# A change to a kernel

A Trainium2 kernel in raw Bass. Each change is traced through the code before it is run; then its result is given, and at the end why.

## The inputs

From the reference program:

~~~python
kernel_name = 'mk_flamingo_gated_d1_seqx_r4_7b8cae'
~~~

The reference program's inputs, by name, type and shape:

~~~text
x: float32 [4, 512, 512]
ctx_1024: float32 [4, 512, 256]
g_xattn: float32 [1]
g_ffn: float32 [1]
L0_xattn_Wq: float32 [128, 256]
L0_xattn_bq: float32 [128]
L0_xattn_Wk: float32 [128, 256]
L0_xattn_bk: float32 [128]
L0_ffn_weight: float32 [512, 512]
L0_ffn_gamma: float32 [512]
L0_ffn_beta: float32 [512]
L0_ffn_ln_weight: float32 [512]
L0_ffn_ln_bias: float32 [512]
~~~

## The kernel

This version passes the check below. Parts that the changes do not touch are left out, as marked.

~~~python
import concourse.bass as bass
from concourse import mybir
from contextlib import ExitStack
def flamingo_block_kernel(nc, x, x_t, ctx_t, g_xattn, g_ffn, wq_t, bq, wk_t, bk,
                          weight_t, gamma, beta, ln_weight, ln_bias_t, out):
    f32 = mybir.dt.float32
    f32r = mybir.dt.float32r
    ALU = mybir.AluOpType
    ACT = mybir.ActivationFunctionType
    AX = mybir.AxisListType
    P = 128
    B, L, N = x.shape
    C = ctx_t.shape[1]
    D = wq_t.shape[1]
    T = L // P
    KN = N // P
    KC = C // P
    EPS = 1e-5
    WARM = 7
    HALF = T // 2
    es = ExitStack()
    with es:
        def sb(name, shape, dt=f32):
            return es.enter_context(nc.sbuf_tensor(name, shape, dt))
        def pb(name, shape):
            return es.enter_context(nc.psum_tensor(name, shape, f32))
        def sem(name):
            return es.enter_context(nc.semaphore(name))
# ... lines 29 to 42 left out
        lnb_col = sb("lnb_col", [P, KN])
        lnb = sb("lnb", [P, KN, P], f32r)
        gates = sb("gates", [P, 2])
        tanh_g = sb("tanh_g", [P, 2])
        w_maxes = sb("w_maxes", [P, KN])
        w_max = sb("w_max", [P, 1])
        w_scale = sb("w_scale", [P, 1])
# ... lines 50 to 55 left out
        x_sb = sb("x_sb", [P, T, N])
# ... lines 57 to 70 left out
        mv1 = sb("mv1", [P, T, 2])
        unread = sb("unread", [P, 2, N])
        neg_mean1 = sb("neg_mean1", [P, T])
        sq_sum1 = sb("sq_sum1", [P, T])
        var1 = sb("var1", [P, T])
        rstd1 = sb("rstd1", [P, T])
        y_scale = sb("y_scale", [P, T])
        y_bias = sb("y_bias", [P, T])
        st2 = sb("st2", [P, T, 6])
        mv2 = sb("mv2", [P, T, 2])
        var2 = sb("var2", [P, T])
        rstd2 = sb("rstd2", [P, T])
        x1 = sb("x1", [P, T, N])
        zw = sb("zw", [P, T, N])
# ... lines 85 to 89 left out
        ps_y = [pb(f"ps_y{i}", [P, L]) for i in range(2)]
# ... lines 91 to 95 left out
        gates_in = sem("gates_in")
# ... lines 97 to 100 left out
        x_in = [sem(f"x_in{t}") for t in range(T)]
        xt_in = [sem(f"xt_in{t}") for t in range(T)]
        out_stored = [sem(f"out_stored{t}") for t in range(T)]
        ident_done = sem("ident_done")
        tanh_done = sem("tanh_done")
# ... lines 106 to 110 left out
        lnb_done = sem("lnb_done")
# ... lines 112 to 136 left out
        mean1_done = sem("mean1_done")
        square1_done = sem("square1_done")
        var1_done = sem("var1_done")
        scale1_done = sem("scale1_done")
        x_biased = sem("x_biased")
        later_zeroed = sem("later_zeroed")
        rstd1_done = sem("rstd1_done")
        ln1_done = sem("ln1_done")
        x1_done = sem("x1_done")
        stat1 = sem("stat1")
        stat2 = sem("stat2")
        rstd2_done = sem("rstd2_done")
        zw_done = sem("zw_done")
        x1b_done = sem("x1b_done")
        out_done = sem("out_done")
        last_out_done = sem("last_out_done")
        last_stored = sem("last_stored")
        STAT2 = 2 * T + 2
        block = es.enter_context(nc.Block())
        score_first = (ps_score[0], ps_score[1], ps_turn[0], ps_turn[1])
        prob_first = (ps_score[0], ps_score[1], ps_ffn[0], ps_y[1])
# ... lines 158 to 160 left out
        half_bank = (ps_ffn[T % 2], ps_score[0])
        def is_first(b):
            return b == 0
        def prob_bank(b, t):
            return (prob_first if is_first(b) else prob_later)[t]
        def score_bank(b, t):
            return score_first[t] if is_first(b) else ps_score[t % 2]
        @block.sync
        def _(sp):
            def load_ctx(b):
                for k in range(KC):
                    sp.dma_start(ctx_sb[:, b, k, :], ctx_t[b, k * P:(k + 1) * P, :]).then_inc(ctx_in[b][k], 16)
            def load_xt(b, t):
                sp.dma_start(xt_raw[:, t, :, :], x_t[b, t, :, :, :]).then_inc(xt_in[t], 16)
            def load_x(b, t):
                sp.dma_start(x_sb[:, t, :], x[b, t * P:(t + 1) * P, :]).then_inc(x_in[t], 16)
            def store(b, t):
                sp.wait_ge(out_done, T * b + t + 1)
                sp.dma_start(out[b, t * P:(t + 1) * P, :], x1[:, t, :]).then_inc(out_stored[t], 16)
            for t in range(T):
                sp.sem_inc(out_stored[t], 16)
            sp.dma_start(wq_sb[:, :, :], wq_t.rearrange("(k p) d -> p k d", p=P)).then_inc(wq_in, 16)
            load_ctx(0)
            sp.dma_start(wk_sb[:, :, :], wk_t.rearrange("(k p) d -> p k d", p=P)).then_inc(wk_in, 16)
            load_ctx(1)
            for b in range(2, B):
                load_ctx(b)
            for t in range(T):
                load_x(0, t)
            for t in range(T):
                load_xt(0, t)
            for k in range(KN):
# ... lines 193 to 196 left out
            def load_next(b, t):
                sp.wait_ge(x1_done, T * b + t + 1)
                load_x(b + 1, t)
                sp.wait_ge(xt_lo_done, T * b + t + 1)
                load_xt(b + 1, t)
# ... lines 202 to 231 left out
        def _(pe):
            def project(b, j):
                if proj_bank[b] is ps_turn:
                    pe.wait_ge(exp_done, T)
                bank = proj_bank[b][j]
                if b == 0 or (b, j) == (1, 0):
                    for k in range(KC):
                        if j == 0:
                            pe.wait_ge(ctx_in[b][k], 16)
                        mm = pe.matmul(bank[:, :], (wq_sb, wk_sb)[j][:, k, :], ctx_sb[:, b, k, :],
                                       start=(k == 0), stop=(k == KC - 1))
                    mm.then_inc(proj_ready, 1)
                    return
                w_hi, w_lo = ((wq_hi, wq_lo), (wk_hi, wk_lo))[j]
                i = b - 1
                pe.wait_ge(w_lo_done, 2)
                pe.wait_ge(ctx_hi_done[i], 1)
                for n, (lhs, rhs) in enumerate(((w_hi, ctx_hi), (w_lo, ctx_hi), (w_hi, ctx_lo))):
                    if n == 2:
                        pe.wait_ge(ctx_lo_done, i + 1)
                    for k in range(KC):
                        mm = pe.matmul(bank[:, :], lhs[:, k, :], rhs[:, i, k, :],
                                       start=(n == 0 and k == 0), stop=(n == 2 and k == KC - 1))
                mm.then_inc(proj_ready, 1)
            def scores(b, t):
                if t == 0:
                    pe.wait_ge(proj_lo, 2 * (b + 1))
                if not is_first(b) and t >= 2:
                    pe.wait_ge(exp_done, T * b + t - 1)
                for i, (lhs, rhs) in enumerate(((q_hi, k_hi), (q_hi, k_lo), (q_lo, k_hi))):
                    mm = pe.matmul(score_bank(b, t)[:, :], lhs[:, b, t * P:(t + 1) * P], rhs[:, b, :],
                                   start=(i == 0), stop=(i == 2))
                mm.then_inc(score_ready, 1)
            def turn(bank, src, ready):
                for k in range(KN):
                    mm = pe.transpose(bank[:, k * P:(k + 1) * P], src[:, k * P:(k + 1) * P], ident[:, :])
                mm.then_inc(ready, 1)
            def turn_prob(b, t):
                pe.wait_ge(prob_done, T * b + t + 1)
                if is_first(b):
                    if t >= 2:
                        pe.wait_ge(proj_lo, (5, 4)[t - 2])
                elif t < 2:
                    pe.wait_ge(exp_done, T * b + t + 3)
                else:
                    pe.wait_ge(x1_done, T * (b - 1) + t + 1)
                turn(prob_bank(b, t), prob[:, t, :], pt_ready)
            def turn_ffn(b, t):
                pe.wait_ge(zw_done, T * b + t + 1)
                turn(ps_turn[t % 2], zw[:, t, :], zt_ready)
            def attend(b, t):
# ... lines 283 to 285 left out
                        pe.wait_ge(pt_lo_done, T * b + 3)
                pe.wait_ge(xt_hi_done, T * b + t + 1)
                if t >= 2:
                    pe.wait_ge(x1_done, T * b + t - 1)
                for i, (lhs, rhs) in enumerate(((xt_hi, pt_hi), (xt_lo, pt_hi), (xt_hi, pt_lo))):
                    if i == 1:
                        pe.wait_ge(xt_lo_done, T * b + t + 1)
# ... lines 293 to 298 left out
            def feed(b, t):
                pe.wait_ge(zt_hi_done, T * b + t + 1)
                pe.wait_ge(ffn_evac, T * b + max(t, 1))
                if is_first(b) and t == 1:
                    pe.wait_ge(scale_done, 1)
                for i, lhs in enumerate((zt_hi, zt_lo)):
                    if i == 1:
                        pe.wait_ge(zt_lo_done, T * b + t + 1)
                    for k in range(KN):
                        mm = pe.matmul(ps_ffn[(t + 1) % 2][:, :], lhs[:, t % 2, k, :], w_sign[:, k, :],
                                       start=(k == 0 and i == 0), stop=(k == KN - 1 and i == 1))
                mm.then_inc(ffn_ready, 1)
            def spread_max():
                pe.wait_ge(wmax_done, KN + 1)
                pe.wait_ge(ffn_evac, 1)
                pe.transpose(ps_ffn[0][:, :P], w_max[:, 0:1].broadcast_to([P, P]), ident[:, :])\
                  .then_inc(max_spread, 1)
            def back(b):
                scores(b + 1, 0)
                attend(b, 1)
                scores(b + 1, 1)
                turn_ffn(b, 0)
                attend(b, 2)
                turn_ffn(b, 1)
                scores(b + 1, 2)
                scores(b + 1, 3)
                if is_first(b):
                    spread_max()
                feed(b, 0)
                attend(b, 3)
                turn_ffn(b, 2)
                turn_prob(b + 1, 0)
                turn_prob(b + 1, 1)
                turn_prob(b + 1, 2)
                feed(b, 1)
                turn_prob(b + 1, 3)
                feed(b, 2)
                turn_ffn(b, 3)
                attend(b + 1, 0)
                feed(b, 3)
# ... lines 339 to 363 left out
            project(0, 0)
            pe.wait_ge(wk_in, 16)
            project(0, 1)
            for t in range(T):
                scores(0, t)
            project(1, 0)
            project(1, 1)
            project(2, 0)
            project(2, 1)
# ... lines 373 to 380 left out
            pe.wait_ge(sign_done, 1)
            pe.wait_ge(lnb_done, 2)
            for k in range(KN):
                mm = pe.matmul(ps_ffn[0][:, :], lnb[:, k, :], w_sign[:, k, :],
# ... lines 385 to 390 left out
        def _(act):
            act.wait_ge(half_done, 1)
            nc.scalar.activation(table_in[:, :], neg_half[:, :], ACT.Tanh).then_inc(table_done, 1)
            act.wait_ge(table_done, 1)
            act.dma_start(bqk[:, 0:1], bq.rearrange("(p a) -> p a", a=1)).then_inc(bias_in, 16)
            act.dma_start(bqk[:, 1:2], bk.rearrange("(p a) -> p a", a=1)).then_inc(bias_in, 16)
            act.dma_start(gates[:, 0:1], g_xattn.rearrange("(a n) -> a n", a=1).broadcast_to([P, 1]))\
               .then_inc(gates_in, 16)
            act.dma_start(gates[:, 1:2], g_ffn.rearrange("(a n) -> a n", a=1).broadcast_to([P, 1]))\
               .then_inc(gates_in, 16)
            act.dma_start(lnb_col[:, :], ln_bias_t[:, :]).then_inc(gates_in, 16)
            def round_qk(b, j):
                dst = (q_hi, k_hi)[j][:, b, :]
                act.wait_ge(proj_ready, 2 * b + j + 1)
                nc.scalar.activation(dst, proj_bank[b][j][:, :], ACT.Identity,
                                     bias=bqk[:, j:j + 1]).then_inc(proj_hi, 1)
            def round_ctx(b):
                for k in range(KC):
                    act.wait_ge(ctx_in[b][k], 16)
                nc.scalar.activation(ctx_hi[:, b - 1, :, :], ctx_sb[:, b, :, :], ACT.Copy)\
                         .then_inc(ctx_hi_done[b - 1], 1)
            def exps(b, t):
                act.wait_ge(max_done, T * b + t + 1)
                nc.scalar.activation(prob[:, t, :], score_bank(b, t)[:, :], ACT.Exp,
                                     bias=neg_max[:, t:t + 1], accum_out=row_sum[:, t:t + 1])\
                         .then_inc(exp_done, 1)
            def normalise(b, t):
                act.wait_ge(inv_done, T * b + t + 1)
                nc.scalar.activation(prob[:, t, :], prob[:, t, :], ACT.Copy,
                                     scale=row_inv[:, t:t + 1]).then_inc(prob_done, 1)
            def split_xt(b, t):
                act.wait_ge(xt_in[t], 16 * (b + 1))
                act.wait_ge(y_ready, T * (b - 1) + t + 1)
                nc.scalar.activation(xt_hi[:, t, :, :], xt_raw[:, t, :, :], ACT.Copy)\
                         .then_inc(xt_hi_done, 1)
            def stats_x(b, t):
                act.wait_ge(x_in[t], 16 * (b + 1))
                nc.scalar.activation(unread[:, 0, :], x_sb[:, t, :], ACT.Copy, scale=-1.0 / N,
                                     accum_out=neg_mean1[:, t:t + 1]).then_inc(mean1_done, 1)
                act.wait_ge(mean1_done, HALF * (b - 1) + t + 1)
                if t > 0:
                    act.wait_ge(square1_done, HALF * (b - 1) + t)
                nc.scalar.activation(unread[:, 1, :], x_sb[:, t, :], ACT.Square, bias=neg_mean1[:, t:t + 1],
                                     accum_out=sq_sum1[:, t:t + 1]).then_inc(square1_done, 1)
            def bias_x(b):
                act.wait_ge(ln1_done, 2 * b + 1)
                for t in range(T):
                    nc.scalar.activation(x_sb[:, t, :], x_sb[:, t, :], ACT.Identity,
                                         bias=y_bias[:, t:t + 1]).then_inc(x_biased, 1)
            def turned_prob_hi(b, t):
                act.wait_ge(pt_ready, T * b + t + 1)
                nc.scalar.activation(pt_hi[:, :, t * P:(t + 1) * P],
                                     prob_bank(b, t)[:, :].rearrange("p (k m) -> p k m", k=KN), ACT.Copy)\
                         .then_inc(pt_hi_done, 1)
            def turned_ffn_hi(b, t):
                act.wait_ge(zt_ready, T * b + t + 1)
                nc.scalar.activation(zt_hi[:, t % 2, :, :],
                                     ps_turn[t % 2][:, :].rearrange("p (k m) -> p k m", k=KN), ACT.Copy)\
                         .then_inc(zt_hi_done, 1)
            def back(b):
                exps(b + 1, 0)
                stats_x(b + 1, 0)
                exps(b + 1, 1)
                normalise(b + 1, 0)
                turned_ffn_hi(b, 0)
                normalise(b + 1, 1)
                turned_ffn_hi(b, 1)
                exps(b + 1, 2)
                exps(b + 1, 3)
                normalise(b + 1, 2)
                normalise(b + 1, 3)
                split_xt(b + 1, 0)
                turned_ffn_hi(b, 2)
                turned_prob_hi(b + 1, 0)
                turned_prob_hi(b + 1, 1)
                turned_prob_hi(b + 1, 2)
                stats_x(b + 1, 1)
                turned_prob_hi(b + 1, 3)
                split_xt(b + 1, 1)
                split_xt(b + 1, 2)
                turned_ffn_hi(b, 3)
                split_xt(b + 1, 3)
                bias_x(b + 1)
            for arrived, w, hi in ((wq_in, wq_sb, wq_hi), (wk_in, wk_sb, wk_hi)):
                act.wait_ge(arrived, 16)
                nc.scalar.activation(hi[:, :, :], w[:, :, :], ACT.Copy).then_inc(w_hi_done, 1)
            act.wait_ge(bias_in, 16 * 2)
            round_qk(0, 0)
            round_qk(0, 1)
            exps(0, 0)
            round_ctx(2)
            exps(0, 1)
            exps(0, 2)
            round_qk(1, 0)
            exps(0, 3)
            act.wait_ge(gates_in, 16 * 3)
            nc.scalar.activation(tanh_g[:, :], gates[:, :], ACT.Tanh).then_inc(tanh_done, 1)
            nc.scalar.activation(lnb[:, :, :P // 2], lnb_col[:, :].unsqueeze(2).broadcast_to([P, KN, P // 2]),
                                 ACT.Copy).then_inc(lnb_done, 1)
            round_qk(1, 1)
            normalise(0, 0)
            normalise(0, 1)
# ... lines 493 to 499 left out
            for k in range(KN):
                act.wait_ge(w_in[k], 16)
            nc.scalar.activation(w_sign[:, :, :], w_raw[:, :, :], ACT.Sign).then_inc(sign_done, 1)
            round_qk(3, 1)
            bias_x(0)
            act.wait_ge(xt_hi_done, HALF)
            for t in range(HALF, T):
                act.wait_ge(xt_in[t], 16)
                nc.scalar.activation(xt_hi[:, t, :, :], xt_raw[:, t, :, :], ACT.Copy).then_inc(xt_hi_done, 1)
            act.wait_ge(rows_in, 48)
            nc.scalar.activation(shift[:, :], shift[:, :], ACT.Copy, scale=tanh_g[:, 1:2])\
                     .then_inc(shift_done, 1)
            act.wait_ge(ffn_ready, 1)
            nc.scalar.activation(shift_h[:, :], ps_ffn[0][:, :], ACT.Copy).then_inc(ffn_evac, 1)
            for b in range(B - 1):
                back(b)
            for t in range(T):
                turned_ffn_hi(B - 1, t)
        @block.vector
        def _(dve):
            def row_max(b, t):
                dve.wait_ge(score_ready, T * b + t + 1)
                nc.vector.tensor_reduce(neg_max[:, t:t + 1], score_bank(b, t)[:, :], AX.X, ALU.max,
                                        negate=True).then_inc(max_done, 1)
            def invert(b, t):
                dve.wait_ge(exp_done, T * b + t + 1)
                nc.vector.reciprocal(row_inv[:, t:t + 1], row_sum[:, t:t + 1]).then_inc(inv_done, 1)
            def rest_qk(b, j):
                dst = (q_lo, k_lo)[j][:, b, :]
                hi = (q_hi, k_hi)[j][:, b, :]
                dve.wait_ge(proj_hi, 2 * b + j + 1)
                nc.vector.scalar_tensor_tensor(out=dst, in0=proj_bank[b][j][:, :], scalar=bqk[:, j:j + 1],
                                               in1=hi.bitcast(f32), op0=ALU.add, op1=ALU.subtract)\
                         .then_inc(proj_lo, 1)
            def round_ctx(b):
                for k in range(KC):
                    dve.wait_ge(ctx_in[b][k], 16)
                nc.vector.tensor_copy(ctx_hi[:, b - 1, :, :], ctx_sb[:, b, :, :]).then_inc(ctx_hi_done[b - 1], 1)
            def stats_x(b, tiles):
                for t in tiles:
                    dve.wait_ge(x_in[t], 16 * (b + 1))
                    nc.vector.bn_stats(st1[:, t, :], x_sb[:, t, :]).then_inc(stat1, 1)
                dve.drain()
                for t in tiles:
                    nc.vector.bn_aggr(mv1[:, t, :], st1[:, t, :]).then_inc(stat1, 1)
            def var_x(b):
                first = is_first(b)
                cols = slice(0 if first else HALF, T)
                if not first:
                    dve.wait_ge(square1_done, HALF * b)
                    nc.vector.tensor_scalar(var1[:, :HALF], sq_sum1[:, :HALF], 1.0 / N, EPS,
                                            ALU.mult, ALU.add).then_inc(var1_done, 1)
                dve.wait_ge(stat1, 2 * T + 2 * HALF * b)
                nc.vector.tensor_scalar(var1[:, cols], mv1[:, cols, 1], EPS, None, ALU.add)\
                         .then_inc(var1_done, 1)
            def scale_x(b):
                first = is_first(b)
                cols = slice(0 if first else HALF, T)
                dve.wait_ge(rstd1_done, b + 1)
                nc.vector.tensor_scalar(y_scale[:, :], rstd1[:, :], tanh_g[:, 0:1], None, ALU.mult)\
                         .then_inc(scale1_done, 1)
                dve.wait_ge(scale1_done, b + 1)
                if not first:
                    nc.vector.tensor_tensor(y_bias[:, :HALF], neg_mean1[:, :HALF], y_scale[:, :HALF],
                                            ALU.mult).then_inc(ln1_done, 1)
                nc.vector.scalar_tensor_tensor(out=y_bias[:, cols], in0=mv1[:, cols, 0], scalar=-1.0,
                                               in1=y_scale[:, cols], op0=ALU.mult, op1=ALU.mult)\
                         .then_inc(ln1_done, 1)
            def add_y(b, t):
                dve.wait_ge(out_stored[t], 16 * (b + 1))
                dve.wait_ge(x_biased, T * b + t + 1)
                dve.wait_ge(y_ready, T * b + t + 1)
                nc.vector.scalar_tensor_tensor(out=x1[:, t, :], in0=ps_y[t % 2][:, :],
                                               scalar=y_scale[:, t:t + 1], in1=x_sb[:, t, :],
                                               op0=ALU.mult, op1=ALU.add).then_inc(x1_done, 1)
            def mean_x1(b, t):
                dve.wait_ge(x1_done, T * b + t + 1)
                nc.vector.bn_stats(st2[:, t, :], x1[:, t, :]).then_inc(stat2, 1)
                dve.drain()
                nc.vector.bn_aggr(mv2[:, t, :], st2[:, t, :]).then_inc(stat2, 1)
            def centre(b, t):
                dve.wait_ge(stat2, STAT2 * b + 2 * t + 2 + t // HALF)
                nc.vector.scalar_tensor_tensor(out=zw[:, t, :], in0=x1[:, t, :], scalar=mv2[:, t, 0:1],
                                               in1=ln_w[:, :], op0=ALU.subtract, op1=ALU.mult)\
                         .then_inc(zw_done, 1)
            def var_both(b, half):
                cols = slice(half * HALF, (half + 1) * HALF)
                nc.vector.tensor_scalar(var2[:, cols], mv2[:, cols, 1], 1.0 + EPS, EPS * EPS,
                                        ALU.mult, ALU.add).then_inc(stat2, 1)
            def turned_prob_lo(b, t):
                dve.wait_ge(pt_hi_done, T * b + t + 1)
                cols = slice(t * P, (t + 1) * P)
                nc.vector.tensor_tensor(pt_lo[:, :, cols], prob_bank(b, t)[:, :].rearrange("p (k m) -> p k m", k=KN),
                                        pt_hi[:, :, cols].bitcast(f32), ALU.subtract).then_inc(pt_lo_done, 1)
            def turned_ffn_lo(b, t):
                dve.wait_ge(zt_hi_done, T * b + t + 1)
                nc.vector.tensor_tensor(zt_lo[:, t % 2, :, :],
                                        ps_turn[t % 2][:, :].rearrange("p (k m) -> p k m", k=KN),
                                        zt_hi[:, t % 2, :, :].bitcast(f32), ALU.subtract).then_inc(zt_lo_done, 1)
            def scale_ffn(b, t):
                dve.wait_ge(ffn_ready, 1 + T * b + t + 1)
                if b == 0 and t == 0:
                    dve.wait_ge(gain_done, 1)
                if t % HALF == 0:
                    dve.wait_ge(rstd2_done, 2 * b + t // HALF + 1)
                if t >= 2:
                    dve.wait_ge(out_done, T * b + t - 1)
                nc.vector.scalar_tensor_tensor(out=ffn[:, t % 2, :], in0=ps_ffn[(t + 1) % 2][:, :],
                                               scalar=rstd2[:, t:t + 1], in1=gain[:, :],
                                               op0=ALU.mult, op1=ALU.mult).then_inc(ffn_evac, 1)
            def back(b):
                row_max(b + 1, 0)
                if is_first(b):
                    weight_max(2)
                else:
                    mean_x1(b, 0)
                    centre(b, 0)
                add_y(b, 1)
                invert(b + 1, 0)
                row_max(b + 1, 1)
                mean_x1(b, 1)
                centre(b, 1)
                invert(b + 1, 1)
                var_both(b, 0)
                if is_first(b):
                    weight_max(3)
                    dve.wait_ge(wmax_done, KN)
                    nc.vector.tensor_reduce(w_max[:, :], w_maxes[:, :], AX.X, ALU.max).then_inc(wmax_done, 1)
                turned_ffn_lo(b, 0)
                add_y(b, 2)
                row_max(b + 1, 2)
                turned_ffn_lo(b, 1)
                row_max(b + 1, 3)
                if is_first(b):
                    dve.wait_ge(max_spread, 1)
                    nc.vector.tensor_reduce(w_scale[:, :], ps_ffn[0][:, :P], AX.X, ALU.max).then_inc(scale_done, 1)
                mean_x1(b, 2)
                invert(b + 1, 2)
                centre(b, 2)
                invert(b + 1, 3)
                stats_x(b + 1, (2,))
                add_y(b, 3)
                mean_x1(b, 3)
                turned_ffn_lo(b, 2)
                scale_ffn(b, 0)
                turned_prob_lo(b + 1, 0)
                centre(b, 3)
                var_both(b, 1)
                turned_prob_lo(b + 1, 1)
                turned_prob_lo(b + 1, 2)
                turned_prob_lo(b + 1, 3)
                stats_x(b + 1, (3,))
                var_x(b + 1)
                scale_ffn(b, 1)
                turned_ffn_lo(b, 3)
                scale_x(b + 1)
                scale_ffn(b, 2)
                add_y(b + 1, 0)
                scale_ffn(b, 3)
            def weight_max(k):
                dve.wait_ge(w_in[k], 16)
                nc.vector.tensor_reduce(w_maxes[:, k:k + 1], w_raw[:, k, :], AX.X, ALU.max,
                                        apply_absolute_value=True).then_inc(wmax_done, 1)
            def last(b):
                mean_x1(b, 0)
                centre(b, 0)
                add_y(b, 1)
                mean_x1(b, 1)
                centre(b, 1)
                var_both(b, 0)
                add_y(b, 2)
                turned_ffn_lo(b, 0)
                mean_x1(b, 2)
                centre(b, 2)
                add_y(b, 3)
                turned_ffn_lo(b, 1)
                mean_x1(b, 3)
                centre(b, 3)
                var_both(b, 1)
                scale_ffn(b, 0)
                turned_ffn_lo(b, 2)
                scale_ffn(b, 1)
# ... lines 682 to 689 left out
                for h, cols in enumerate(halves):
                    dve.wait_ge(ffn_ready, 1 + T * b + t + 1 + h)
                    nc.vector.scalar_tensor_tensor(out=ffn[:, 2, cols], in0=half_bank[h][:, cols],
                                                   scalar=rstd2[:, t:t + 1], in1=gain[:, cols],
                                                   op0=ALU.mult, op1=ALU.mult).then_inc(ffn_evac, 1)
                dve.wait_ge(x1b_done, T * b + t + 1)
                for h, cols in enumerate(halves):
                    dve.wait_ge(ffn_evac, 1 + T * b + t + 1 + h)
                    nc.vector.tensor_tensor(x1[:, t, cols], x1[:, t, cols], ffn[:, 2, cols], ALU.add)\
                             .then_inc(last_out_done, 1)
            nc.vector.memset(q_lo[:, B - 1, :].bitcast(f32), 0.0).then_inc(later_zeroed, 1)
            for j, (w, hi, lo) in enumerate(((wq_sb, wq_hi, wq_lo), (wk_sb, wk_hi, wk_lo))):
                dve.wait_ge(w_hi_done, j + 1)
                nc.vector.tensor_tensor(lo[:, :, :], w[:, :, :], hi[:, :, :].bitcast(f32), ALU.subtract)\
                         .then_inc(w_lo_done, 1)
            dve.wait_ge(bias_in, 16 * 2)
            rest_qk(0, 0)
            rest_qk(0, 1)
            round_ctx(1)
            for t in range(T):
                row_max(0, t)
            round_ctx(3)
            stats_x(0, (0,))
            stats_x(0, (1,))
            stats_x(0, (2,))
            for t in range(3):
                invert(0, t)
            invert(0, 3)
            rest_qk(1, 0)
            rest_qk(1, 1)
            stats_x(0, (3,))
            var_x(0)
            rest_qk(2, 0)
            weight_max(0)
            rest_qk(2, 1)
            for t in range(T):
                turned_prob_lo(0, t)
            dve.wait_ge(tanh_done, 1)
            scale_x(0)
            rest_qk(3, 0)
            rest_qk(3, 1)
            add_y(0, 0)
# ... lines 732 to 739 left out
        def _(pool):
            def split_xt(b, t):
                pool.wait_ge(xt_hi_done, T * b + t + 1)
                nc.gpsimd.tensor_tensor(xt_lo[:, t, :, :], xt_raw[:, t, :, :],
                                        xt_hi[:, t, :, :].bitcast(f32), ALU.subtract).then_inc(xt_lo_done, 1)
            def rest_ctx(b):
                pool.wait_ge(ctx_hi_done[b - 1], 1)
                nc.gpsimd.tensor_tensor(ctx_lo[:, b - 1, :, :], ctx_sb[:, b, :, :],
                                        ctx_hi[:, b - 1, :, :].bitcast(f32), ALU.subtract)\
                         .then_inc(ctx_lo_done, 1)
            def add_shift(b, t):
                pool.wait_ge(zw_done, T * b + t + 1)
                nc.gpsimd.tensor_tensor(x1[:, t, :], x1[:, t, :], shift[:, :], ALU.add).then_inc(x1b_done, 1)
            def add_ffn(b, t):
                pool.wait_ge(ffn_evac, 1 + T * b + t + 1)
                pool.wait_ge(x1b_done, T * b + t + 1)
                nc.gpsimd.tensor_tensor(x1[:, t, :], x1[:, t, :], ffn[:, t % 2, :], ALU.add)\
                         .then_inc(out_done, 1)
            def power1(b):
                pool.wait_ge(var1_done, 2 * b + 1)
                nc.gpsimd.tensor_tensor(rstd1[:, :], var1[:, :], neg_half[:, :], ALU.pow)\
                         .then_inc(rstd1_done, 1)
            def power2(b, half):
                pool.wait_ge(stat2, STAT2 * b + (half + 1) * (2 * HALF + 1))
                cols = slice(half * HALF, (half + 1) * HALF)
                nc.gpsimd.tensor_tensor(rstd2[:, cols], var2[:, cols], neg_half[:, cols], ALU.pow)\
                         .then_inc(rstd2_done, 1)
            def back(b):
                add_shift(b, 0)
                add_shift(b, 1)
                if b > 0:
                    power2(b, 0)
                split_xt(b + 1, 0)
                add_shift(b, 2)
                add_ffn(b, 0)
                add_shift(b, 3)
                power2(b, 1)
                power1(b + 1)
                split_xt(b + 1, 1)
                add_ffn(b, 1)
                split_xt(b + 1, 2)
                add_ffn(b, 2)
                split_xt(b + 1, 3)
                add_ffn(b, 3)
            def last(b):
                add_shift(b, 0)
                add_shift(b, 1)
                power2(b, 0)
                add_shift(b, 2)
                power2(b, 1)
                add_ffn(b, 0)
                add_ffn(b, 1)
                add_shift(b, 3)
            nc.gpsimd.memset(neg_half[:, :], -0.5).then_inc(half_done, 1)
            nc.gpsimd.memset(q_hi[:, B - 1, :].bitcast(f32), 0.0).then_inc(later_zeroed, 1)
            nc.gpsimd.memset(ident[:, :], 0.0).then_inc(ident_done, 1)
            pool.wait_ge(ident_done, 1)
            nc.gpsimd.affine_select(out=ident[:, :], in_=ident[:, :], compare_op=ALU.not_equal, fill=1.0,
                                    base=0, pattern=[[-1, P]], channel_multiplier=1).then_inc(ident_done, 1)
            rest_ctx(1)
            rest_ctx(2)
            pool.wait_ge(lnb_done, 1)
            nc.gpsimd.tensor_tensor(lnb[:, :, P // 2:], lnb_col[:, :].unsqueeze(2).broadcast_to([P, KN, P // 2]),
                                    lnb[:, :, :P // 2].bitcast(f32), ALU.subtract).then_inc(lnb_done, 1)
            rest_ctx(3)
            for t in range(HALF):
                pool.wait_ge(xt_in[t], 16)
                nc.gpsimd.tensor_copy(xt_hi[:, t, :, :], xt_raw[:, t, :, :]).then_inc(xt_hi_done, 1)
                split_xt(0, t)
                if t == 0:
                    pool.wait_ge(half_done, 1)
                    power1(0)
            for t in range(HALF, T):
                split_xt(0, t)
            pool.wait_ge(ffn_evac, 1)
            pool.wait_ge(swap_in, 32)
            nc.gpsimd.tensor_tensor(shift_h[:, :], shift_h[:, :], h_swap[:, :], ALU.add).then_inc(shift_done, 1)
            power2(0, 0)
            pool.wait_ge(scale_done, 1)
            pool.wait_ge(tanh_done, 1)
            nc.gpsimd.tensor_tensor(w_scale[:, :], w_scale[:, :], tanh_g[:, 1:2], ALU.mult)\
                     .then_inc(scale_done, 1)
            pool.wait_ge(rows_in, 48)
            pool.wait_ge(scale_done, 2)
            nc.gpsimd.tensor_tensor(gain[:, :], gain[:, :], w_scale[:, 0:1].broadcast_to([P, N]), ALU.mult)\
                     .then_inc(gain_done, 1)
            pool.wait_ge(gain_done, 1)
            pool.wait_ge(shift_done, 2)
            nc.gpsimd.tensor_tensor(shift_h[:, :], shift_h[:, :], gain[:, :], ALU.mult).then_inc(shift_done, 1)
            pool.wait_ge(shift_done, 3)
            nc.gpsimd.tensor_tensor(shift[:, :], shift[:, :], shift_h[:, :], ALU.add).then_inc(shift_done, 1)
            pool.wait_ge(shift_done, 4)
            for b in range(B - 1):
                back(b)
            last(B - 1)
def kernel(x, ctx_1024, g_xattn, g_ffn, L0_xattn_Wq, L0_xattn_bq, L0_xattn_Wk, L0_xattn_bk,
# ... lines 836 to 841 left out
    B, L, N = x.shape
    P = 128
# ... lines 844 to 862 left out
    for name, a in feeds.items():
        a = _np.ascontiguousarray(a)
        arrays[f"in_{name}_dram"] = a
        args.append(nc.dram_tensor(f"in_{name}_dram", a.shape, _mybir.dt.from_np(a.dtype),
                                   kind="ExternalInput").ap())
    out = nc.dram_tensor("out_dram", (B, L, N), _mybir.dt.from_np(x.dtype), kind="ExternalOutput").ap()
# ... lines 869 to 872 left out
~~~

## The check

Each version is built for the chip and then run in the instruction-level simulator with its race detector on. The run must end, and the outputs must be finite and agree with the reference within bounds. A version can fail by a data race, a semaphore race, a deadlock, NaN or inf, wrong values, a read of memory that it has not written, or a refusal by the build. The simulator fills memory that was never written with NaN and refuses most reads of bytes that still belong to an earlier tile.

## Change 1, to the kernel above

~~~diff
--- before.py
+++ after.py
@@ -43,7 +43,7 @@
         lnb_col = sb("lnb_col", [P, KN])
         lnb = sb("lnb", [P, KN, P], f32r)
         gates = sb("gates", [P, 2])
-        tanh_g = sb("tanh_g", [P, 2])
+        tanh_g = sb("tanh_g", [P, 3])
         w_maxes = sb("w_maxes", [P, KN])
         w_max = sb("w_max", [P, 1])
         w_scale = sb("w_scale", [P, 1])
@@ -75,6 +75,7 @@
         var1 = sb("var1", [P, T])
         rstd1 = sb("rstd1", [P, T])
         y_scale = sb("y_scale", [P, T])
+        y_back = sb("y_back", [P, T])
         y_bias = sb("y_bias", [P, T])
         st2 = sb("st2", [P, T, 6])
         mv2 = sb("mv2", [P, T, 2])
@@ -137,10 +138,11 @@
         mean1_done = sem("mean1_done")
         square1_done = sem("square1_done")
         var1_done = sem("var1_done")
+        power1_done = sem("power1_done")
         scale1_done = sem("scale1_done")
-        x_biased = sem("x_biased")
+        x1_moved = sem("x1_moved")
         later_zeroed = sem("later_zeroed")
-        rstd1_done = sem("rstd1_done")
+        var2_done = sem("var2_done")
         ln1_done = sem("ln1_done")
         x1_done = sem("x1_done")
         stat1 = sem("stat1")
@@ -151,7 +153,7 @@
         out_done = sem("out_done")
         last_out_done = sem("last_out_done")
         last_stored = sem("last_stored")
-        STAT2 = 2 * T + 2
+        STAT2 = 2 * T
         block = es.enter_context(nc.Block())
         score_first = (ps_score[0], ps_score[1], ps_turn[0], ps_turn[1])
         prob_first = (ps_score[0], ps_score[1], ps_ffn[0], ps_y[1])
@@ -183,10 +185,10 @@
             load_ctx(0)
             sp.dma_start(wk_sb[:, :, :], wk_t.rearrange("(k p) d -> p k d", p=P)).then_inc(wk_in, 16)
             load_ctx(1)
+            for t in range(T):
+                load_x(0, t)
             for b in range(2, B):
                 load_ctx(b)
-            for t in range(T):
-                load_x(0, t)
             for t in range(T):
                 load_xt(0, t)
             for k in range(KN):
@@ -274,7 +276,7 @@
                 elif t < 2:
                     pe.wait_ge(exp_done, T * b + t + 3)
                 else:
-                    pe.wait_ge(x1_done, T * (b - 1) + t + 1)
+                    pe.wait_ge(x1_moved, T * (b - 1) + t + 1)
                 turn(prob_bank(b, t), prob[:, t, :], pt_ready)
             def turn_ffn(b, t):
                 pe.wait_ge(zw_done, T * b + t + 1)
@@ -286,7 +288,7 @@
                         pe.wait_ge(pt_lo_done, T * b + 3)
                 pe.wait_ge(xt_hi_done, T * b + t + 1)
                 if t >= 2:
-                    pe.wait_ge(x1_done, T * b + t - 1)
+                    pe.wait_ge(x1_moved, T * b + t - 1)
                 for i, (lhs, rhs) in enumerate(((xt_hi, pt_hi), (xt_lo, pt_hi), (xt_hi, pt_lo))):
                     if i == 1:
                         pe.wait_ge(xt_lo_done, T * b + t + 1)
@@ -364,9 +366,9 @@
             project(0, 0)
             pe.wait_ge(wk_in, 16)
             project(0, 1)
+            project(1, 0)
             for t in range(T):
                 scores(0, t)
-            project(1, 0)
             project(1, 1)
             project(2, 0)
             project(2, 1)
@@ -432,11 +434,12 @@
                     act.wait_ge(square1_done, HALF * (b - 1) + t)
                 nc.scalar.activation(unread[:, 1, :], x_sb[:, t, :], ACT.Square, bias=neg_mean1[:, t:t + 1],
                                      accum_out=sq_sum1[:, t:t + 1]).then_inc(square1_done, 1)
-            def bias_x(b):
-                act.wait_ge(ln1_done, 2 * b + 1)
-                for t in range(T):
-                    nc.scalar.activation(x_sb[:, t, :], x_sb[:, t, :], ACT.Identity,
-                                         bias=y_bias[:, t:t + 1]).then_inc(x_biased, 1)
+            def move_x1(b, t):
+                act.wait_ge(zw_done, T * b + t + 1)
+                act.wait_ge(ln1_done, 2 * (b + 1))
+                act.wait_ge(out_stored[t], 16 * (b + 1))
+                nc.scalar.activation(x1[:, t, :], ps_y[t % 2][:, :], ACT.Identity,
+                                     bias=y_bias[:, t:t + 1]).then_inc(x1_moved, 1)
             def turned_prob_hi(b, t):
                 act.wait_ge(pt_ready, T * b + t + 1)
                 nc.scalar.activation(pt_hi[:, :, t * P:(t + 1) * P],
@@ -448,8 +451,10 @@
                                      ps_turn[t % 2][:, :].rearrange("p (k m) -> p k m", k=KN), ACT.Copy)\
                          .then_inc(zt_hi_done, 1)
             def back(b):
+                move_x1(b, 0)
                 exps(b + 1, 0)
                 stats_x(b + 1, 0)
+                move_x1(b, 1)
                 exps(b + 1, 1)
                 normalise(b + 1, 0)
                 turned_ffn_hi(b, 0)
@@ -457,11 +462,13 @@
                 turned_ffn_hi(b, 1)
                 exps(b + 1, 2)
                 exps(b + 1, 3)
+                move_x1(b, 2)
                 normalise(b + 1, 2)
                 normalise(b + 1, 3)
                 split_xt(b + 1, 0)
                 turned_ffn_hi(b, 2)
                 turned_prob_hi(b + 1, 0)
+                move_x1(b, 3)
                 turned_prob_hi(b + 1, 1)
                 turned_prob_hi(b + 1, 2)
                 stats_x(b + 1, 1)
@@ -470,23 +477,23 @@
                 split_xt(b + 1, 2)
                 turned_ffn_hi(b, 3)
                 split_xt(b + 1, 3)
-                bias_x(b + 1)
             for arrived, w, hi in ((wq_in, wq_sb, wq_hi), (wk_in, wk_sb, wk_hi)):
                 act.wait_ge(arrived, 16)
                 nc.scalar.activation(hi[:, :, :], w[:, :, :], ACT.Copy).then_inc(w_hi_done, 1)
             act.wait_ge(bias_in, 16 * 2)
             round_qk(0, 0)
+            act.wait_ge(gates_in, 16 * 3)
+            nc.scalar.activation(tanh_g[:, 0:2], gates[:, :], ACT.Tanh).then_inc(tanh_done, 1)
+            nc.scalar.activation(tanh_g[:, 2:3], gates[:, 0:1], ACT.Tanh, scale=-1.0).then_inc(tanh_done, 1)
             round_qk(0, 1)
+            nc.scalar.activation(lnb[:, :, :P // 2], lnb_col[:, :].unsqueeze(2).broadcast_to([P, KN, P // 2]),
+                                 ACT.Copy).then_inc(lnb_done, 1)
+            round_qk(1, 0)
+            round_ctx(2)
             exps(0, 0)
-            round_ctx(2)
             exps(0, 1)
             exps(0, 2)
-            round_qk(1, 0)
             exps(0, 3)
-            act.wait_ge(gates_in, 16 * 3)
-            nc.scalar.activation(tanh_g[:, :], gates[:, :], ACT.Tanh).then_inc(tanh_done, 1)
-            nc.scalar.activation(lnb[:, :, :P // 2], lnb_col[:, :].unsqueeze(2).broadcast_to([P, KN, P // 2]),
-                                 ACT.Copy).then_inc(lnb_done, 1)
             round_qk(1, 1)
             normalise(0, 0)
             normalise(0, 1)
@@ -501,7 +508,6 @@
                 act.wait_ge(w_in[k], 16)
             nc.scalar.activation(w_sign[:, :, :], w_raw[:, :, :], ACT.Sign).then_inc(sign_done, 1)
             round_qk(3, 1)
-            bias_x(0)
             act.wait_ge(xt_hi_done, HALF)
             for t in range(HALF, T):
                 act.wait_ge(xt_in[t], 16)
@@ -513,8 +519,14 @@
             nc.scalar.activation(shift_h[:, :], ps_ffn[0][:, :], ACT.Copy).then_inc(ffn_evac, 1)
             for b in range(B - 1):
                 back(b)
-            for t in range(T):
-                turned_ffn_hi(B - 1, t)
+            move_x1(B - 1, 0)
+            move_x1(B - 1, 1)
+            turned_ffn_hi(B - 1, 0)
+            move_x1(B - 1, 2)
+            turned_ffn_hi(B - 1, 1)
+            turned_ffn_hi(B - 1, 2)
+            move_x1(B - 1, 3)
+            turned_ffn_hi(B - 1, 3)
         @block.vector
         def _(dve):
             def row_max(b, t):
@@ -542,50 +554,25 @@
                 dve.drain()
                 for t in tiles:
                     nc.vector.bn_aggr(mv1[:, t, :], st1[:, t, :]).then_inc(stat1, 1)
-            def var_x(b):
-                first = is_first(b)
-                cols = slice(0 if first else HALF, T)
-                if not first:
-                    dve.wait_ge(square1_done, HALF * b)
-                    nc.vector.tensor_scalar(var1[:, :HALF], sq_sum1[:, :HALF], 1.0 / N, EPS,
-                                            ALU.mult, ALU.add).then_inc(var1_done, 1)
-                dve.wait_ge(stat1, 2 * T + 2 * HALF * b)
-                nc.vector.tensor_scalar(var1[:, cols], mv1[:, cols, 1], EPS, None, ALU.add)\
-                         .then_inc(var1_done, 1)
-            def scale_x(b):
-                first = is_first(b)
-                cols = slice(0 if first else HALF, T)
-                dve.wait_ge(rstd1_done, b + 1)
-                nc.vector.tensor_scalar(y_scale[:, :], rstd1[:, :], tanh_g[:, 0:1], None, ALU.mult)\
-                         .then_inc(scale1_done, 1)
-                dve.wait_ge(scale1_done, b + 1)
-                if not first:
-                    nc.vector.tensor_tensor(y_bias[:, :HALF], neg_mean1[:, :HALF], y_scale[:, :HALF],
-                                            ALU.mult).then_inc(ln1_done, 1)
-                nc.vector.scalar_tensor_tensor(out=y_bias[:, cols], in0=mv1[:, cols, 0], scalar=-1.0,
-                                               in1=y_scale[:, cols], op0=ALU.mult, op1=ALU.mult)\
-                         .then_inc(ln1_done, 1)
             def add_y(b, t):
-                dve.wait_ge(out_stored[t], 16 * (b + 1))
-                dve.wait_ge(x_biased, T * b + t + 1)
+                dve.wait_ge(x_in[t], 16 * (b + 1))
+                dve.wait_ge(ln1_done, 2 * (b + 1))
                 dve.wait_ge(y_ready, T * b + t + 1)
-                nc.vector.scalar_tensor_tensor(out=x1[:, t, :], in0=ps_y[t % 2][:, :],
+                nc.vector.scalar_tensor_tensor(out=ps_y[t % 2][:, :], in0=ps_y[t % 2][:, :],
                                                scalar=y_scale[:, t:t + 1], in1=x_sb[:, t, :],
                                                op0=ALU.mult, op1=ALU.add).then_inc(x1_done, 1)
             def mean_x1(b, t):
                 dve.wait_ge(x1_done, T * b + t + 1)
-                nc.vector.bn_stats(st2[:, t, :], x1[:, t, :]).then_inc(stat2, 1)
+                nc.vector.bn_stats(st2[:, t, :], ps_y[t % 2][:, :]).then_inc(stat2, 1)
                 dve.drain()
+                if t % HALF == 0 and b > 0:
+                    dve.wait_ge(var2_done, 2 * b + t // HALF - 1)
                 nc.vector.bn_aggr(mv2[:, t, :], st2[:, t, :]).then_inc(stat2, 1)
             def centre(b, t):
-                dve.wait_ge(stat2, STAT2 * b + 2 * t + 2 + t // HALF)
-                nc.vector.scalar_tensor_tensor(out=zw[:, t, :], in0=x1[:, t, :], scalar=mv2[:, t, 0:1],
+                dve.wait_ge(stat2, STAT2 * b + 2 * t + 2)
+                nc.vector.scalar_tensor_tensor(out=zw[:, t, :], in0=ps_y[t % 2][:, :], scalar=mv2[:, t, 0:1],
                                                in1=ln_w[:, :], op0=ALU.subtract, op1=ALU.mult)\
                          .then_inc(zw_done, 1)
-            def var_both(b, half):
-                cols = slice(half * HALF, (half + 1) * HALF)
-                nc.vector.tensor_scalar(var2[:, cols], mv2[:, cols, 1], 1.0 + EPS, EPS * EPS,
-                                        ALU.mult, ALU.add).then_inc(stat2, 1)
             def turned_prob_lo(b, t):
                 dve.wait_ge(pt_hi_done, T * b + t + 1)
                 cols = slice(t * P, (t + 1) * P)
@@ -620,7 +607,6 @@
                 mean_x1(b, 1)
                 centre(b, 1)
                 invert(b + 1, 1)
-                var_both(b, 0)
                 if is_first(b):
                     weight_max(3)
                     dve.wait_ge(wmax_done, KN)
@@ -640,19 +626,16 @@
                 stats_x(b + 1, (2,))
                 add_y(b, 3)
                 mean_x1(b, 3)
+                centre(b, 3)
                 turned_ffn_lo(b, 2)
                 scale_ffn(b, 0)
                 turned_prob_lo(b + 1, 0)
-                centre(b, 3)
-                var_both(b, 1)
                 turned_prob_lo(b + 1, 1)
                 turned_prob_lo(b + 1, 2)
                 turned_prob_lo(b + 1, 3)
                 stats_x(b + 1, (3,))
-                var_x(b + 1)
                 scale_ffn(b, 1)
                 turned_ffn_lo(b, 3)
-                scale_x(b + 1)
                 scale_ffn(b, 2)
                 add_y(b + 1, 0)
                 scale_ffn(b, 3)
@@ -666,7 +649,6 @@
                 add_y(b, 1)
                 mean_x1(b, 1)
                 centre(b, 1)
-                var_both(b, 0)
                 add_y(b, 2)
                 turned_ffn_lo(b, 0)
                 mean_x1(b, 2)
@@ -675,7 +657,6 @@
                 turned_ffn_lo(b, 1)
                 mean_x1(b, 3)
                 centre(b, 3)
-                var_both(b, 1)
                 scale_ffn(b, 0)
                 turned_ffn_lo(b, 2)
                 scale_ffn(b, 1)
@@ -703,29 +684,26 @@
                 nc.vector.tensor_tensor(lo[:, :, :], w[:, :, :], hi[:, :, :].bitcast(f32), ALU.subtract)\
                          .then_inc(w_lo_done, 1)
             dve.wait_ge(bias_in, 16 * 2)
+            round_ctx(1)
             rest_qk(0, 0)
+            stats_x(0, (0,))
             rest_qk(0, 1)
-            round_ctx(1)
+            stats_x(0, (1,))
             for t in range(T):
                 row_max(0, t)
-            round_ctx(3)
-            stats_x(0, (0,))
-            stats_x(0, (1,))
             stats_x(0, (2,))
             for t in range(3):
                 invert(0, t)
+            round_ctx(3)
             invert(0, 3)
             rest_qk(1, 0)
             rest_qk(1, 1)
             stats_x(0, (3,))
-            var_x(0)
             rest_qk(2, 0)
             weight_max(0)
             rest_qk(2, 1)
             for t in range(T):
                 turned_prob_lo(0, t)
-            dve.wait_ge(tanh_done, 1)
-            scale_x(0)
             rest_qk(3, 0)
             rest_qk(3, 1)
             add_y(0, 0)
@@ -748,20 +726,45 @@
                                         ctx_hi[:, b - 1, :, :].bitcast(f32), ALU.subtract)\
                          .then_inc(ctx_lo_done, 1)
             def add_shift(b, t):
-                pool.wait_ge(zw_done, T * b + t + 1)
+                pool.wait_ge(x1_moved, T * b + t + 1)
                 nc.gpsimd.tensor_tensor(x1[:, t, :], x1[:, t, :], shift[:, :], ALU.add).then_inc(x1b_done, 1)
             def add_ffn(b, t):
                 pool.wait_ge(ffn_evac, 1 + T * b + t + 1)
                 pool.wait_ge(x1b_done, T * b + t + 1)
                 nc.gpsimd.tensor_tensor(x1[:, t, :], x1[:, t, :], ffn[:, t % 2, :], ALU.add)\
                          .then_inc(out_done, 1)
-            def power1(b):
+            def scale_x(b):
+                first = is_first(b)
+                cols = slice(0 if first else HALF, T)
+                if not first:
+                    pool.wait_ge(square1_done, HALF * b)
+                    nc.gpsimd.tensor_scalar(var1[:, :HALF], sq_sum1[:, :HALF], 1.0 / N, EPS,
+                                            ALU.mult, ALU.add).then_inc(var1_done, 1)
+                pool.wait_ge(stat1, 2 * T + 2 * HALF * b)
+                nc.gpsimd.tensor_scalar(var1[:, cols], mv1[:, cols, 1], 1.0, EPS, ALU.mult, ALU.add)\
+                         .then_inc(var1_done, 1)
                 pool.wait_ge(var1_done, 2 * b + 1)
                 nc.gpsimd.tensor_tensor(rstd1[:, :], var1[:, :], neg_half[:, :], ALU.pow)\
-                         .then_inc(rstd1_done, 1)
+                         .then_inc(power1_done, 1)
+                pool.wait_ge(power1_done, b + 1)
+                if not first:
+                    pool.wait_ge(x1_moved, T * b)
+                nc.gpsimd.tensor_tensor(y_scale[:, :], rstd1[:, :], tanh_g[:, 0:1].broadcast_to([P, T]),
+                                        ALU.mult).then_inc(ln1_done, 1)
+                nc.gpsimd.tensor_tensor(y_back[:, :], rstd1[:, :], tanh_g[:, 2:3].broadcast_to([P, T]),
+                                        ALU.mult).then_inc(scale1_done, 1)
+                pool.wait_ge(scale1_done, max(2 * b, 1))
+                if not first:
+                    nc.gpsimd.tensor_tensor(y_bias[:, :HALF], neg_mean1[:, :HALF], y_scale[:, :HALF], ALU.mult)\
+                             .then_inc(scale1_done, 1)
+                nc.gpsimd.tensor_tensor(y_bias[:, cols], mv1[:, cols, 0], y_back[:, cols], ALU.mult)\
+                         .then_inc(ln1_done, 1)
             def power2(b, half):
-                pool.wait_ge(stat2, STAT2 * b + (half + 1) * (2 * HALF + 1))
+                pool.wait_ge(stat2, STAT2 * b + (half + 1) * 2 * HALF)
                 cols = slice(half * HALF, (half + 1) * HALF)
+                nc.gpsimd.tensor_scalar(var2[:, cols], mv2[:, cols, 1], 1.0 + EPS, EPS * EPS,
+                                        ALU.mult, ALU.add).then_inc(var2_done, 1)
+                pool.wait_ge(var2_done, 2 * b + half + 1)
                 nc.gpsimd.tensor_tensor(rstd2[:, cols], var2[:, cols], neg_half[:, cols], ALU.pow)\
                          .then_inc(rstd2_done, 1)
             def back(b):
@@ -774,7 +777,7 @@
                 add_ffn(b, 0)
                 add_shift(b, 3)
                 power2(b, 1)
-                power1(b + 1)
+                scale_x(b + 1)
                 split_xt(b + 1, 1)
                 add_ffn(b, 1)
                 split_xt(b + 1, 2)
@@ -808,7 +811,8 @@
                 split_xt(0, t)
                 if t == 0:
                     pool.wait_ge(half_done, 1)
-                    power1(0)
+                    pool.wait_ge(tanh_done, 2)
+                    scale_x(0)
             for t in range(HALF, T):
                 split_xt(0, t)
             pool.wait_ge(ffn_evac, 1)
@@ -816,7 +820,7 @@
             nc.gpsimd.tensor_tensor(shift_h[:, :], shift_h[:, :], h_swap[:, :], ALU.add).then_inc(shift_done, 1)
             power2(0, 0)
             pool.wait_ge(scale_done, 1)
-            pool.wait_ge(tanh_done, 1)
+            pool.wait_ge(tanh_done, 2)
             nc.gpsimd.tensor_tensor(w_scale[:, :], w_scale[:, :], tanh_g[:, 1:2], ALU.mult)\
                      .then_inc(scale_done, 1)
             pool.wait_ge(rows_in, 48)
~~~

### Trace

1. The hunks in order.
   - `tanh_g` grows to `[P, 3]`. `y_back` `[P, T]` is new.
   - Semaphores: `power1_done`, `x1_moved` and `var2_done` come in; `x_biased` and `rstd1_done` go out. `STAT2` becomes `2 * T`.
   - SP: `load_x(0, t)` goes before `load_ctx(2..)`.
   - PE: `turn_prob` (t >= 2) and `attend` wait on `x1_moved` instead of `x1_done`. `project(1, 0)` goes before `scores(0, *)`.
   - ACT: `bias_x` is removed. `move_x1` copies `ps_y` plus `y_bias` to `x1`. The prologue is reordered and there is a second Tanh.
   - DVE: `var_x`, `scale_x` and `var_both` are removed. `add_y` writes `ps_y` in place, and `mean_x1` and `centre` read `ps_y`. `centre(b, 3)` and some prologue calls move.
   - Pool: `scale_x` takes over `var1`, `rstd1`, `y_scale` and `y_bias`. `power2` computes `var2`. `add_shift` waits on `x1_moved`.

2. Space and operands. Growth is 4 + 16 bytes per partition and one semaphore net, so no sum is needed. All new Pool operands are SBUF tensors. `add_y` writes fp32 into PSUM from VectorE with one PSUM tensor input, `in0`, and `centre` likewise has one. The Trainium skill allows 4-byte VectorE writes to PSUM and at most one PSUM tensor input. `move_x1` reads PSUM on ScalarE with a `[P, 1]` bias. All of these are legal.

3. Arithmetic. `ps_y` becomes y*rstd*tanh + x, and `move_x1` adds `y_bias`. For b = 0, `y_bias` = mean * rstd * tanh(-g); for the later first half it is `neg_mean1 * y_scale`. Both equal -mean*rstd*tanh. `mean_x1` and `centre` now work without `y_bias`, but that is one constant per row, so the centred value and the variance are unchanged. `var2` keeps `1.0 + EPS, EPS * EPS`. Values hold.

4. Counts.
   - `stat2`: two per tile, eight per batch. `centre(1, 2)` waits 8+4+2 = 14, its own `bn_aggr`. `power2(b, half)` waits 8b+4 or 8b+8.
   - `var1_done`: 1 at b = 0, 3 at b = 1, matching `2 * b + 1`.
   - `scale1_done`: after `y_back` it is 1, 2, 4, 6 for b = 0..3, matching `max(2 * b, 1)`.
   - `ln1_done`: two per batch, the second from the last `y_bias`, matching `2 * (b + 1)`.
   - `var2_done`: `mean_x1(b, 0)` waits 2b-1, which is `power2(b-1, 0)`; t = 2 waits 2b, which is `power2(b-1, 1)`. These are the readers of the `mv2` half about to be rewritten.

5. Is the first-half `y_bias` write visible at `ln1_done`? It increments `scale1_done`, which ACT does not wait on, but it precedes the `y_bias[:, cols]` instruction on Pool. The skill gives the Pool queue as strict FIFO per core, with completion only when all eight cores are done, so the later completion covers the earlier write. The same argument covers `y_scale` behind the wait on `y_back`; every access is to the core's own partitions, so the stale cross-core case does not arise.

6. Does `ps_y` have one user at a time? Chain for tile t: `y_ready`, `add_y`, `x1_done`, `bn_stats`, `stat2`, `centre`, `zw_done`, `move_x1`, `x1_moved`. `attend(b, 2)` waits `x1_moved` 4b+1, which is `move_x1(b, 0)`; `attend(b, 3)` waits 4b+2. `attend(b + 1, 0)` follows `turn_prob(b + 1, 3)` on PE, which waits 4b+4. `turn_prob(b + 1, 2)` waits 4b+3. DVE's next `add_y` on the bank comes only after a new `y_ready`. No bank conflict shows.

7. Who overwrites what `scale_x(b)` reads or writes? It waits `x1_moved` T*b before `y_scale`; each move follows `zw_done`, hence every `add_y` of the previous batch. `neg_mean1`, `sq_sum1` and `mv1` are rewritten only after `x_in` of the next batch, which needs `x1_done`, which needs `ln1_done` of this one. `x1` is rewritten by `move_x1` behind `out_stored[t]` at 16(b+1), the store of the previous batch. Ordered.

8. Waits lost with `bias_x(0)`: ACT later reads `tanh_g[:, 1:2]` in scaling `shift`, and the old `ln1_done` wait carried Tanh's completion back. Now `act.wait_ge(xt_hi_done, HALF)` does it: the second increment is Pool's copy for t = 1, issued after `scale_x(0)`, which follows `pool.wait_ge(tanh_done, 2)`. Closed.

9. `project(1, 0)` before `scores(0, 0)` loses the `proj_lo` 2 wait in front of it. Does its bank collide with `proj_bank[0]`? That table is left out. The waits `(5, 4)` for `ps_ffn[0]` and `ps_y[1]` point to batch 1 in `ps_y` and batch 2 in `ps_ffn`. Batch 0's banks cannot be settled from the print, so this stays a small risk. Its operands are guarded by `ctx_in[1]`.

10. Prologue deadlock. ACT's `round_qk(1, 0)` needs `proj_ready` 3, which PE now issues before the scores. DVE's `stats_x(0, (0,))` needs only SP loads. Pool's `rest_ctx(2)` needs ACT's `round_ctx(2)`, which precedes `exps`. `rest_ctx(3)` needs DVE's `round_ctx(3)` after `invert` 0..2, hence `exps`, which need no Pool work beyond. `scale_x(0)` waits `stat1` 8: `stats_x(0, (3,))` follows `rest_qk(1, 1)`, which needs `project(1, 1)`, hence `ctx_lo_done` 1, and ACT's `round_qk(1, 1)` behind `exps`. Progress. `mean_x1(0, 0)` and `centre(0, 0)` lie in left-out lines.

11. Steady state, `back(b)`. `move_x1(b, 0)` needs `centre(b, 0)`, after `row_max(b + 1, 0)` and `scores(b + 1, 0)`: free. `move_x1(b, 1)` needs `centre(b, 1)`, before any wait on `exps(b + 1, 1)`. `add_y(b, 2)` needs `attend(b, 2)`, hence move 0. `move_x1(b, 2)` follows `exps(b + 1, 3)`, whose `row_max` precedes `centre(b, 2)`. `move_x1(b, 3)` follows `turned_prob_hi(b + 1, 0)`, which PE reaches after `feed(b, 0)` and `turn_ffn(b, 2)`; neither needs move 3. `scale_x(b + 1)` on Pool then gets 4b+4, and `stats_x(b + 1, (3,))` does not need the Pool work behind it. `scale_ffn(b, 2)` needs `add_ffn(b, 0)` and `power2(b, 1)`, both ahead of `scale_x`. No cycle.

12. The last batch: ACT's moves 0 and 1 precede `turned_ffn_hi` 0; move 2 needs `centre` 2, behind `turned_ffn_lo` 0 only; move 3 follows `turned_ffn_hi` 2. `add_shift(b, 3)` is Pool's last and waits 16. PE's tail is partly left out, but the printed queues make no cycle.

13. Weighing. No fault was found. The riskiest new access is `move_x1` reading `ps_y` against DVE and the next `attend`; it is closed by `act.wait_ge(zw_done, T * b + t + 1)` and `pe.wait_ge(x1_moved, T * b + t - 1)`. Left over are the unseen `proj_bank` and the first-half `y_bias` write that rests on Pool's in-order completion. The forecast is a pass.

Verdict before the run: it passes the check (chance of passing: 77 in 100).

### Result

The version passed the check. It also gave the right result on a Trainium2 chip.

## Why change 1 passed

A near version deadlocked:

~~~text
DeadlockException: Deadlock detected!
simulate(): machine quiescent with 38 timeline(s) still parked — deadlock:
  core 0 I-103: parked on SemWait { wait: SyncWait { sync_type: semaphore, id: 181, ant_name: Some("out_done"), wait_mode: sem_ge_imm, wait_value: Some(2), wait_reg: None }, receive_overhead_ns: 0 }
  core 0 I-1056: parked on SemWait { wait: SyncWait { sync_type: semaphore, id: 179, ant_name: Some("zw_done"), wait_mode: sem_ge_imm, wait_value: Some(5), wait_reg: None }, receive_overhead_ns: 4 }
[cut]
~~~

From that version to this one:

~~~diff
--- before.py
+++ after.py
@@ -754,5 +754,5 @@
                 nc.gpsimd.tensor_tensor(y_back[:, :], rstd1[:, :], tanh_g[:, 2:3].broadcast_to([P, T]),
                                         ALU.mult).then_inc(scale1_done, 1)
-                pool.wait_ge(scale1_done, 2 * b + 1)
+                pool.wait_ge(scale1_done, max(2 * b, 1))
                 if not first:
                     nc.gpsimd.tensor_tensor(y_bias[:, :HALF], neg_mean1[:, :HALF], y_scale[:, :HALF], ALU.mult)\
~~~

The easiest place to break is the new `scale1_done` count inside Pool's `scale_x`. Each call increments it once at `y_back`, and calls after the first increment it again at `y_bias[:, :HALF]`, behind the wait. With four batches, the values reached before the wait are 1, 2, 4 and 6. `pool.wait_ge(scale1_done, max(2 * b, 1))` asks for exactly 1, 2, 4 and 6, so each wait needs only instructions already issued, and it still covers the fresh `y_back`.

The near version asked for `2 * b + 1`. At b = 0 that is 1 and is met. At b = 1 it is 3, while only 2 increments precede it; the third comes from the instruction behind the wait on the same queue. Pool therefore stops in `scale_x(1)`.

The message fits. `add_ffn(0, 1)` comes after `scale_x(1)` in Pool's `back(0)`, so `out_done` stays at 1; the wait for 2 is likely `store(0, 1)`. `ln1_done` stays at 3, `add_y(1, 0)` wants 4, so `centre(1, 0)` never brings `zw_done` to 5; that waiter is likely `move_x1(1, 0)`, since PE stops before `turn_ffn(1, 0)`, in `attend(1, 1)`, where `xt_lo_done` 6 needs the `split_xt(1, 1)` behind `scale_x(1)`.

The deciding rule comes from the code: a wait must not count an increment issued behind it on its own queue.

The trace in hindsight. The forecast was right. Step 4 decided it: its recount "after `y_back` it is 1, 2, 4, 6 for b = 0..3" is the very count on which the near version failed. Steps 11 and 12 then cleared the wider queues for cycles. Step 9 rested on the left-out `proj_bank`, and steps 10 and 12 on partly unprinted `mean_x1(0, 0)` and PE tail. The pass settles those doubts for the simulated run, and the chip run gave the right result. Step 5's in-order Pool completion was not isolated by any run.

To carry over. When work is moved to another engine and one semaphore is incremented a different number of times on the first trip, list the value reached just before each wait, trip by trip, and check that no wait counts an increment issued behind it on the same queue.
